# A change to a kernel

A Trainium2 kernel in raw Bass. Each change is traced through the code before it is run; then its result is given, and at the end why.

## The inputs

The reference program's inputs, by name, type and shape:

~~~text
x: float32 [32, 64, 128, 128]
L0_conv_W_Q: float32 [8, 64, 8]
L0_conv_W_K: float32 [8, 64, 8]
L0_conv_W_V: float32 [8, 64, 8]
L0_conv_W_O: float32 [64, 64]
L0_conv_ffn1_w: float32 [64, 64]
L0_conv_ffn1_b: float32 [64]
L0_conv_ffn2_w: float32 [64, 64]
L0_conv_ffn2_b: float32 [64]
L0_conv_g1: float32 [64]
L0_conv_b1: float32 [64]
L0_conv_g2: float32 [64]
L0_conv_b2: float32 [64]
L1_conv_norm1_g: float32 [64]
L1_conv_norm1_b: float32 [64]
L1_conv_fgn_l1_w: float32 [32, 128]
L1_conv_fgn_dw_w: float32 [32, 1, 3, 3]
L1_conv_fgn_gc_w: float32 [32, 32]
L1_conv_fgn_gc_b: float32 [32]
L1_conv_fgn_head_w: float32 [1152, 32]
L1_conv_fgn_head_b: float32 [1152]
L1_conv_norm2_g: float32 [64]
L1_conv_norm2_b: float32 [64]
L1_conv_ffn1_w: float32 [128, 64]
L1_conv_ffn_dw_w: float32 [128, 1, 3, 3]
L1_conv_se1_w: float32 [32, 128]
L1_conv_se1_b: float32 [32]
L1_conv_se2_w: float32 [128, 32]
L1_conv_se2_b: float32 [128]
L1_conv_ffn2_w: float32 [64, 128]
L1_conv_ffn2_b: float32 [64]
~~~

## The kernel

This version passes the check below. Parts that the changes do not touch are left out, as marked.

~~~python
from contextlib import ExitStack
import concourse.bass as bass
from concourse import mybir
F32 = mybir.dt.float32
F32R = mybir.dt.float32r
ALU = mybir.AluOpType
ACT = mybir.ActivationFunctionType
X = mybir.AxisListType.X
P = 128
C = 64
H = W = 128
KX = W // 2 + 1
KG = 33
NH, HD = 8, 8
RPC = 4
CH = RPC * W
NCH = (H // 2) // RPC
NY = 32
FG = 32
NQ = 4
QY = H // NQ
KR = 5
NK = KX // KR
FN = KR * QY
T9 = 9
PI = 3.1415925025939941
HALF_PI = 1.5707963267948966
TINY = 1e-30
SET_LN_EXP = 6
SET_SIGMOID = 2
HEAD_W1H2, HEAD_B1, HEAD_B2, HEAD_W1H1, HEAD_W2H1 = 0, FG, FG + 1, 2 * FG, 3 * FG
HEAD_GROUPS = (HEAD_W1H2, HEAD_W1H1, HEAD_W2H1)
VECS = ["g1", "b1", "f1b", "f2b", "g2", "b2", "n1g", "n1b", "n2g", "n2b", "ob", "gcb", "se2b",
        "se1b", "gate_mul", "gate_add", "minus_b2", "eps", "half_pi", "three", "tiny_mag", "tiny", "minus4", "se2b3", "f2c"]
NLOADED = VECS.index("eps")
def build(nc, x, vec, tabs, wqkv, wo, f1t, f2, l1t, dwt, gct, head, head_b, w1t, d9, se1t, se2t, w2t, ones, out):
    n_img = x.shape[0]
    ctx = ExitStack()
    with ctx:
        def sb(name, n, parts=P, dtype=F32):
            return ctx.enter_context(nc.sbuf_tensor(name, [parts, n], dtype))
        def sem(name):
            return ctx.enter_context(nc.semaphore(name))
        TB = sb("tables", 3 * P + 130 + 3 * 256 + P)
        o = [0]
        def tab(n):
            o[0] += n
            return TB[:, o[0] - n:o[0]]
        IDN, CEN, ONE = tab(P), tab(P), tab(P)
        DFTW = tab(130)
        DRE, DIM = tab(256), tab(256)
        ICS = tab(256)
        IFW = tab(P)
        V = sb("vectors", len(VECS))
        WQ = sb("w_qkv", 3 * 2 * C)
        WO = sb("w_o", P)
        W1 = sb("w_ffn1", P)
        W2 = sb("w_ffn2", P)
        LW = sb("w_local", NQ * P)
        DW = sb("w_dw", T9)
        GC = sb("w_gate", P)
        HW = sb("w_head", T9 * P)
        NEGI = sb("neg_identity", P, dtype=F32R)
        CW1 = sb("w_conv1", T9 * P, dtype=F32R)
        CW2 = sb("w_conv2", T9 * P, dtype=F32R)
        PR = sb("parts", T9 * P + 2 * FN + 4 * FN, dtype=F32R)
        SE1 = sb("w_se1", FG)
        SE2 = sb("w_se2", P, FG)
        WF = sb("w_out", 2 * P)
        SM = sb("small", 64)
        XC = sb("x_chan", NCH * CH)
        AR = sb("arena", 35844)
        PS = ctx.enter_context(nc.psum_tensor("ps", [P, 8, 512], F32))
        def vec_of(name, parts=P):
            i = VECS.index(name)
            return V[0:parts, i:i + 1]
        def area(off, n):
            return AR[:, off:off + n]
        XP1 = area(0, 8192)
        o[0] = 8192
        def part(n):
            o[0] += n
            return area(o[0] - n, n)
        PROD = part(RPC * 2 * 512)
        PV = [part(RPC * 2 * 512) for _ in range(2)]
        QS = [part(RPC * 384) for _ in range(2)]
        XN = [part(CH) for _ in range(4)]
        SC, EX, PB, OS, Y0, Y1 = (part(CH) for _ in range(6))
        SQ = [part(CH) for _ in range(3)]
        RS = [part(CH) for _ in range(3)]
        XH = [part(CH) for _ in range(3)]
        XT = part(CH)
        MX, SU, RI = part(C), part(C), part(C)
        AF = area(8192, 2 * KG * P)
        RE, IM, MG, TT = (area(16640 + i * KG * H, KG * H) for i in range(4))
        MPW = H + 2
        MP = area(0, (KX + 2) * MPW)
        LPW = QY + 2
        LP = area(8710, (KX + 2) * LPW)
        AC, UU = area(31200, KX * QY), area(13068, KX * QY)
        LOC = area(16640, NQ * KX * QY)
        HWG = PR[:, 0:T9 * P]
        MXF = [PR[:, T9 * P + i * FN:T9 * P + (i + 1) * FN] for i in range(2)]
        LOCP = [PR[:, T9 * P + (2 + i) * FN:T9 * P + (3 + i) * FN] for i in range(4)]
        FMP = area(24960, KX * H)
        PD = [area(8710 + i * T9 * FN, T9 * FN) for i in range(4)]
        EE = [area(14470, T9 * FN), area(33280, T9 * FN)]
        DEN = [area(15910 + i * FN, FN) for i in range(2)]
        RDN = [area(34720 + i * FN, FN) for i in range(4)]
        LSUM, GMUL = SM[:, 40:45], SM[:, 45:46]
        FM2, FP2 = area(0, KG * H), area(4224, KG * H)
        SN, CO = area(8448, KG * H), area(12672, KG * H)
        ZA, ZB = area(16896, C * P), area(25088, C * P)
        BF = area(0, C * P)
        XPW = W + 2
        XP = area(0, (H + 2) * XPW)
        HID = area(16900, H * W)
        o[0] = 33284
        SQE = part(CH)
        RSE = SQE
        XNE = [part(CH) for _ in range(2)]
        XW = [PR[:, i * 6 * XPW:(i + 1) * 6 * XPW] for i in range(2)]
        UE = [part(CH) for _ in range(2)]
        OB = [area(i * CH, CH) for i in range(4)]
        WS = area(4 * CH, 2 * P)
        SUMH = SM[:, 8:8 + NY]
# ... lines 127 to 129 left out
        WN = area((2 * T9 + 1) * P, P)
# ... lines 131 to 171 left out
        s_probs = sem("s_probs")
        s_dft_w_made = sem("s_dft_w_made")
        s_dft_h_made = sem("s_dft_h_made")
        s_mag_squared = sem("s_mag_squared")
        s_re_copied = sem("s_re_copied")
        s_im_copied = sem("s_im_copied")
        s_re_square = sem("s_re_square")
        s_im_square = sem("s_im_square")
        s_im_square_last = sem("s_im_square_last")
        s_mag_ln = sem("s_mag_ln")
        s_mag = sem("s_mag")
        s_im_abs = sem("s_im_abs")
        s_phase_den_ln = sem("s_phase_den_ln")
        s_im_factor = sem("s_im_factor")
        s_im_factor_last = sem("s_im_factor_last")
        s_phase_den = sem("s_phase_den")
        s_mag_done = sem("s_mag_done")
        s_mag_done_last = sem("s_mag_done_last")
        s_half_tan = sem("s_half_tan")
        s_half_angle = sem("s_half_angle")
        s_phase_den_inv = sem("s_phase_den_inv")
        s_im_sign = sem("s_im_sign")
        s_borders_zeroed = sem("s_borders_zeroed")
        s_phase_done = sem("s_phase_done")
        s_spectrum_padded = sem("s_spectrum_padded")
        s_local_copied = sem("s_local_copied")
        s_local_made = sem("s_local_made")
        s_local_sum = sem("s_local_sum")
        s_gate_logit = sem("s_gate_logit")
        s_dw_taps = sem("s_dw_taps")
        s_local_relu3 = sem("s_local_relu3")
        s_gate = sem("s_gate")
        s_local_swish = sem("s_local_swish")
        s_head_in_part1 = sem("s_head_in_part1")
        s_head_in_made = sem("s_head_in_made")
        s_rows_part1 = sem("s_rows_part1")
        s_rows_made = sem("s_rows_made")
        s_gate_factor = sem("s_gate_factor")
        s_head_part1 = sem("s_head_part1")
        s_head_gated = sem("s_head_gated")
        s_filt_logits = sem("s_filt_logits")
        s_filt_shifted = sem("s_filt_shifted")
        s_filtered = sem("s_filtered")
        s_filt_weighted = sem("s_filt_weighted")
        s_filt_max = sem("s_filt_max")
        s_filt_exp = sem("s_filt_exp")
        s_filt_sum_inv = sem("s_filt_sum_inv")
        s_filt_sum = sem("s_filt_sum")
        s_filt_products = sem("s_filt_products")
        s_filt_ln = sem("s_filt_ln")
        s_im_made = sem("s_im_made")
        s_re_made = sem("s_re_made")
        s_spec_transposed = sem("s_spec_transposed")
        s_idft_h_made = sem("s_idft_h_made")
        s_x2_done = sem("s_x2_done")
# ... lines 227 to 238 left out
        s_hidden_sum = sem("s_hidden_sum")
        s_se1_made = sem("s_se1_made")
        s_se1_relu = sem("s_se1_relu")
        s_se2_made = sem("s_se2_made")
        s_w_out_scaled = sem("s_w_out_scaled")
        s_projected = sem("s_projected")
        s_out_ready = sem("s_out_ready")
        s_conv_relu3 = sem("s_conv_relu3")
        s_ln4 = sem("s_ln4")
        s_rstd4 = sem("s_rstd4")
        s_normed4 = sem("s_normed4")
        s_se2_relu = sem("s_se2_relu")
        s_se_gate = sem("s_se_gate")
        s_weights_zeroed = sem("s_weights_zeroed")
        s_weights_loaded = sem("s_weights_loaded")
        s_weights_made = sem("s_weights_made")
        s_vec_constants = sem("s_vec_constants")
        s_ffn2_folded = sem("s_ffn2_folded")
        s_dft_w_copied = [sem(f"s_dft_w_copied{i}") for i in range(2)]
        s_idft_h_copied = [sem(f"s_idft_h_copied{i}") for i in range(2)]
        s_spec_copied = [sem(f"s_spec_copied{i}") for i in range(2)]
        s_rows_moved = [sem(f"s_rows_moved{i}") for i in range(4)]
        s_written = [sem(f"s_written{i}") for i in range(4)]
        s_x_loaded = [sem(f"s_x_loaded{i}") for i in range(2)]
        s_filtered_moved = [sem(f"s_filtered_moved{i}") for i in range(4)]
        s_local_moved = [sem(f"s_local_moved{i}") for i in range(2)]
        def bank(b, n=512, off=0):
            return PS[:, b, off:off + n]
        lay3 = lambda a, n: a.rearrange("p (a b) -> p a b", b=n)
        def later(n, least=1):
            return not isinstance(n, int) or n >= least
        SUM_FIRST, SUM_THEN = (0, 1), (2, 3)
        QKV_BANK = (2, 3, 0, 2)
        XFIRST = 2
        def a_pe(pe, im, k, u, live):
            qk, _, at, ff, nm, tr = live
            if qk:
                if isinstance(k, int) and k == 0:
                    pe.wait_ge(s_x_loaded[0], (im + 1) * (XFIRST * 32))
                if isinstance(k, int) and k == 2 * XFIRST:
                    pe.wait_ge(s_x_loaded[1], (im + 1) * ((NCH // 2 - XFIRST) * 32))
                if later(k):
                    pe.wait_ge(s_qkv_copied, im * (NCH * RPC) + RPC * k)
                pe.matmul(bank(0), CEN, XC[:, bass.ds(k * CH, CH)], start=True, stop=True).then_inc(s_centred1, 1)
            if ff:
                pe.wait_ge(s_attn_relu, im * NCH + k - 2)
                pe.matmul(bank(5), W1[:, :], Y0, start=True, stop=True).then_inc(s_ffn1_made, 1)
            if qk:
                pe.wait_ge(s_square1, im * NCH + k + 1)
# ... lines 288 to 310 left out
            def sum_values(rows):
                pvv = PV[u % 2].rearrange("p (m r c) -> p r m c", r=RPC, m=NH)
                for r in rows:
                    for m in range(NH // 2):
                        i = pe.matmul(bank(4, W, r * W), pvv[:, r, m], IDN, start=(r == 0 and m == 0),
                                      stop=(r == RPC - 1 and m == NH // 2 - 1), skip_group_check=True)
                return i
# ... lines 318 to 345 left out
            if at:
# ... lines 347 to 350 left out
                pe.matmul(bank(5), IDN, XN[(u - 2) % 4], start=False, stop=True).then_inc(s_attn_projected, 1)
        def rstd(act, im, k, src, dst, var, last_read, ln, done):
            act.wait_ge(var, im * NCH + k + 1)
            if later(k):
                act.wait_ge(last_read, im * NCH + k)
            act.activation(dst, src, ACT.Ln, bias=vec_of("eps")).then_inc(ln, 1)
            act.wait_ge(ln, im * NCH + k + 1)
            act.activation(dst, dst, ACT.Exp, scale=-0.5).then_inc(done, 1)
        def a_act(act, im, k, u, live):
            qk, sm, at, ff, nm, tr = live
# ... lines 361 to 373 left out
            if tr:
                kk = k - 5
                act.wait_ge(s_transposed, im * NCH + kk + 1)
                dst = XP1.rearrange("p (s h c) -> p s h c", s=2, c=C)[:, :, bass.ds(kk * RPC, RPC), :]
                act.activation(dst, bank(5).rearrange("p (r s c) -> p s r c", r=RPC, s=2), ACT.Copy).then_inc(s_pixels_copied, 1)
            if qk:
                act.wait_ge(s_scaled1, im * NCH + k + 1)
                act.activation(XN[u % 4], XH[0], ACT.Identity, bias=vec_of("b1")).then_inc(s_normed1, 1)
            if sm:
                kk = k - 1
                act.wait_ge(s_scores_shifted, im * NCH + kk + 1)
                act.activation(EX, SC, ACT.Exp, scale=HD ** -0.5).then_inc(s_score_exp, 1)
            if ff:
                rstd(act, im, k - 3, bank(1), RS[1], s_var2, s_scaled2, s_ln2, s_rstd2)
            def take_qkv(rows):
                qsv = QS[u % 2].rearrange("p (j r c) -> p r j c", j=3, r=RPC)
                for r in rows:
                    act.wait_ge(s_qkv_made, im * (NCH * RPC) + RPC * k + r + 1)
                    act.activation(qsv[:, r], bank(QKV_BANK[r], 384).rearrange("p (j c) -> p j c", j=3),
                                   ACT.Copy).then_inc(s_qkv_copied, 1)
            if qk:
                if later(k, 2):
# ... lines 396 to 404 left out
            if at:
                act.wait_ge(s_attn_summed, im * NCH + k - 1)
                act.activation(OS, bank(4), ACT.Copy).then_inc(s_attn_copied, 1)
            if ff:
                act.wait_ge(s_centred3, im * NCH + k - 2)
# ... lines 410 to 413 left out
        def a_dve(dve, im, k, u, live):
            qk, sm, _, ff, nm, _ = live
            if sm:
# ... lines 417 to 419 left out
                if later(kk):
                    dve.wait_ge(s_score_exp, im * NCH + kk)
                dve.tensor_reduce(SC, lay3(PROD, HD), X, ALU.add).then_inc(s_scores, 1)
            if qk:
                dve.wait_ge(s_rstd1, im * NCH + k + 1)
# ... lines 425 to 441 left out
            if sm:
                kk = k - 1
                ex = lay3(EX, NH)
                dve.wait_ge(s_score_exp, im * NCH + kk + 1)
                dve.tensor_reduce(SU, ex, X, ALU.add).then_inc(s_exp_sum, 1)
                dve.wait_ge(s_exp_sum, im * NCH + kk + 1)
                dve.reciprocal(RI, SU).then_inc(s_exp_sum_inv, 1)
                dve.wait_ge(s_exp_sum_inv, im * NCH + kk + 1)
                if later(kk):
                    dve.wait_ge(s_pv_products, im * NCH + kk)
                dve.tensor_tensor(lay3(PB, NH), ex, RI.unsqueeze(2).broadcast_to([P, C, NH]), ALU.mult).then_inc(s_probs, 1)
            if ff:
                kk = k - 3
# ... lines 455 to 457 left out
                dve.scalar_tensor_tensor(out=XH[1], in0=bank(6), scalar=vec_of("f2c"), in1=RS[1],
                                         op0=ALU.add, op1=ALU.mult).then_inc(s_scaled2, 1)
                dve.wait_ge(s_scaled2, im * NCH + kk + 1)
                dve.scalar_tensor_tensor(out=XH[1], in0=XH[1], scalar=vec_of("g2"), in1=XC[:, bass.ds(kk * CH, CH)],
                                         op0=ALU.mult, op1=ALU.add).then_inc(s_residual_added, 1)
            if qk:
                q = QS[u % 2].rearrange("p (j g n d) -> p j g n d", j=3, g=2 * RPC, n=NH)
# ... lines 465 to 469 left out
                dve.tensor_tensor(pr, q[:, 0].unsqueeze(3).broadcast_to(shape),
                                  q[:, 1].unsqueeze(2).broadcast_to(shape), ALU.mult).then_inc(s_qk_products, 1)
        def a_pool(pool, im, k, u, live):
            if live[1]:
                kk = k - 1
                pool.wait_ge(s_probs, im * NCH + kk + 1)
                if later(kk, 2):
                    pool.wait_ge(s_attn_summed, im * NCH + kk - 1)
                v = QS[(u - 1) % 2].rearrange("p (j r s m d) -> p j r s m d", j=3, r=RPC, s=2, m=NH)[:, 2]
                pb = PB.rearrange("p (r s n m) -> p r s n m", r=RPC, s=2, n=NH)
# ... lines 480 to 485 left out
                i.then_inc(s_pv_products, 1)
                pool.wait_ge(s_pv_products, im * NCH + kk + 1)
                n = NH // 2 * CH
                pool.tensor_tensor(tile_[:, 0:n], tile_[:, 0:n], tile_[:, n:2 * n], ALU.add).then_inc(s_pv_halved, 1)
        def pipeline(eng, stage, im):
            live = lambda k: tuple(0 <= k - j < NCH for j in range(6))
            for k in range(8):
                stage(eng, im, k, k % 4, live(k))
            with eng.Fori(2, NCH // 4) as k4:
                for u in range(4):
                    stage(eng, im, k4 * 4 + u, u, (True,) * 6)
            for k in range(NCH, NCH + 5):
                stage(eng, im, k, k % 4, live(k))
# ... lines 499 to 501 left out
        ENDS = (NB2 // 2, NB2 - 2, NB2)
        NP = len(ENDS)
        PIECES = [(B2[a][0], sum(n for _, n in B2[a:b])) for a, b in zip((0,) + ENDS, ENDS)]
        af = AF.rearrange("p (r k m) -> p r k m", r=2, k=KG)
        afc = AF.rearrange("p (r k g c) -> p r k g c", r=2, k=KG, g=2)
        def piece(a, p):
            return a[:, PIECES[p][0] * H:(PIECES[p][0] + PIECES[p][1]) * H]
# ... lines 509 to 533 left out
        def b1_evac(eng, im, me, copy):
            for g, (c0, n) in enumerate(B1):
                if g % 2 == me:
                    eng.wait_ge(s_dft_w_made, im * NB1 + g + 1)
                    src = bank(g % 4, n * 130).rearrange("p (c r k) -> p r k c", c=n, r=2)
                    for h in range(2):
                        i = copy(afc[:, :, :, h, c0:c0 + n], src[:, :, 32 * h:32 * h + KG])
                    i.then_inc(s_dft_w_copied[me], 1)
        def b_act(act, im):
            b1_evac(act, im, 0, lambda o_, i_: act.activation(o_, i_, ACT.Copy))
            def power(dst, src, p, expo, bias, ready, ln, done):
                act.wait_ge(ready, im * NP + p + 1)
                act.activation(piece(dst, p), piece(src, p), ACT.Ln, bias=vec_of(bias)).then_inc(ln, 1)
                act.wait_ge(ln, im * NP + p + 1)
                act.activation(piece(dst, p), piece(dst, p), ACT.Exp, scale=expo).then_inc(done, 1)
            def magnitude(p):
                power(MG, MG, p, 0.5, "tiny", s_mag_squared, s_mag_ln, s_mag)
            def absolute(p):
                act.wait_ge(s_mag_squared, im * NP + p + 1)
                act.activation(piece(TT, p), piece(IM, p), ACT.Abs).then_inc(s_im_abs, 1)
            def inverse(p):
                power(TT, TT, p, -1.0, "tiny", s_phase_den, s_phase_den_ln, s_phase_den_inv)
            def re_square(p):
                act.wait_ge(s_re_copied, im * NB2 + ENDS[p])
                act.activation(piece(MG, p), piece(RE, p), ACT.Square).then_inc(s_re_square, 1)
            for g, (k0, n) in enumerate(B2):
                act.wait_ge(s_dft_h_made, im * NB2 + g + 1)
                act.activation(RE[:, k0 * H:(k0 + n) * H], bank(2 * (g % 4), n * H), ACT.Copy).then_inc(s_re_copied, 1)
                if g == ENDS[0] - 1:
                    re_square(0)
# ... lines 564 to 579 left out
            act.activation(piece(MG, 2), piece(MG, 2), ACT.Identity, bias=vec_of("tiny_mag")).then_inc(s_mag_done_last, 1)
            act.wait_ge(s_im_sign, (im + 1) * NP)
            act.activation(piece(IM, 2), piece(IM, 2), ACT.Copy, scale=-4.0).then_inc(s_im_factor_last, 1)
            for p in range(NP):
                act.wait_ge(s_half_tan, im * NP + p + 1)
                act.activation(piece(RE, p), piece(RE, p), ACT.Arctan).then_inc(s_half_angle, 1)
        def b_dve(dve, im):
            b1_evac(dve, im, 1, lambda o_, i_: dve.tensor_copy(o_, i_))
            def sums(p):
                dve.wait_ge(s_re_square, im * NP + p + 1)
                if p < NP - 1:
                    dve.wait_ge(s_im_square, im * (NP - 1) + p + 1)
                else:
                    dve.wait_ge(s_im_square_last, im + 1)
                dve.tensor_tensor(piece(MG, p), piece(MG, p), piece(TT, p), ALU.add).then_inc(s_mag_squared, 1)
            def denominator(p):
                dve.wait_ge(s_im_abs, im * NP + p + 1)
                dve.tensor_scalar(piece(IM, p), piece(IM, p), 0.0, 0.5, ALU.is_ge, ALU.subtract).then_inc(s_im_sign, 1)
                dve.wait_ge(s_mag, im * NP + p + 1)
                dve.tensor_tensor(piece(TT, p), piece(TT, p), piece(MG, p), ALU.add).then_inc(s_phase_den, 1)
            def half_tan(p):
                dve.wait_ge(s_phase_den_inv, im * NP + p + 1)
                dve.scalar_tensor_tensor(out=piece(RE, p), in0=piece(RE, p), scalar=TINY, in1=piece(TT, p),
                                         op0=ALU.add, op1=ALU.mult).then_inc(s_half_tan, 1)
            for g, (k0, n) in enumerate(B2):
                dve.wait_ge(s_dft_h_made, im * NB2 + g + 1)
                dve.tensor_copy(IM[:, k0 * H:(k0 + n) * H], bank(2 * (g % 4) + 1, n * H)).then_inc(s_im_copied, 1)
                if g == ENDS[0]:
                    sums(0)
# ... lines 609 to 618 left out
            dve.wait_ge(s_dft_h_made, (im + 1) * NB2)
            dve.memset(mp[:, 0:KX + 2:KX + 1, :], 0.0).then_inc(s_borders_zeroed, 1)
            dve.memset(mp[:, 1:KX + 1, 0:MPW:MPW - 1], 0.0).then_inc(s_borders_zeroed, 1)
            dve.memset(lp[:, 0:KX + 2:KX + 1, :], 0.0).then_inc(s_borders_zeroed, 1)
            for p in range(NP):
                dve.wait_ge(s_half_angle, im * NP + p + 1)
                if p < NP - 1:
                    dve.wait_ge(s_im_factor, im * (NP - 1) + p + 1)
                else:
                    dve.wait_ge(s_im_factor_last, im + 1)
                dve.scalar_tensor_tensor(out=piece(RE, p), in0=piece(RE, p), scalar=0.5 * HALF_PI, in1=piece(IM, p),
                                         op0=ALU.subtract, op1=ALU.mult).then_inc(s_phase_done, 1)
        def b_pool(pool, im):
            whole = lambda name, p: vec_of(name).broadcast_to([P, PIECES[p][1] * H])
            for p in range(NP - 1):
                pool.wait_ge(s_im_copied, im * NB2 + ENDS[p])
                pool.tensor_tensor(piece(TT, p), piece(IM, p), piece(IM, p), ALU.mult).then_inc(s_im_square, 1)
            for p in range(NP - 1):
                pool.wait_ge(s_phase_den, im * NP + p + 1)
                pool.tensor_tensor(piece(MG, p), piece(MG, p), whole("tiny_mag", p), ALU.add).then_inc(s_mag_done, 1)
                pool.tensor_tensor(piece(IM, p), piece(IM, p), whole("minus4", p), ALU.mult).then_inc(s_im_factor, 1)
        mp = MP.rearrange("p (k y) -> p k y", y=MPW)
        lp = LP.rearrange("p (k y) -> p k y", y=LPW)
        xpv = XP.rearrange("p (r c) -> p r c", c=XPW)
        def b_sync(sp, im):
            sp.wait_ge(s_dft_h_made, (im + 1) * NB2)
            for lo, src in ((0, MG), (C, RE)):
                for p, (k0, n) in enumerate(PIECES):
                    if src is RE:
                        sp.wait_ge(s_phase_done, im * NP + p + 1)
                    elif p < NP - 1:
                        sp.wait_ge(s_mag_done, im * (NP - 1) + p + 1)
                    else:
                        sp.wait_ge(s_mag_done_last, im + 1)
                    v = lay3(src, H)
                    k1 = max(k0, 1)
                    sp.dma_start(mp[lo:lo + C, 1 + k0:1 + k0 + n, 1:1 + H], v[0:C, k0:k0 + n]).then_inc(s_spectrum_padded, 16)
                    sp.dma_start(mp[lo:lo + C, 33 + k1:33 + k0 + n, 1:1 + H], v[C:P, k1:k0 + n]).then_inc(s_spectrum_padded, 16)
        C1R = 13
        NC1 = KX // C1R
        def c_pe(pe, im):
            pe.wait_ge(s_spectrum_padded, (im + 1) * (64 * NP))
            pe.wait_ge(s_borders_zeroed, (im + 1) * 3)
            for g in range(NC1):
                if g >= 2:
                    pe.wait_ge(s_local_copied, im * NC1 + g - 1)
                for q in range(NQ):
                    i = pe.matmul(bank(g % 2, C1R * LPW), LW[:, q * P:(q + 1) * P],
                                  mp[:, 1 + g * C1R:1 + (g + 1) * C1R, q * QY:q * QY + LPW],
                                  start=(q == 0), stop=(q == NQ - 1))
                i.then_inc(s_local_made, 1)
            pe.wait_ge(s_local_sum, im + 1)
            pe.matmul(bank(2, 1), GC[:, :], SM[:, 0:1], start=True, stop=True).then_inc(s_gate_logit, 1)
        CUT = [0] + [C1R * (g + 1) - 1 for g in range(NC1 - 1)] + [KX]
        FIRST = 3
        def cut(a, g):
            return a[:, CUT[g] * QY:CUT[g + 1] * QY]
        def c_act(act, im):
            load_set(act, SET_SIGMOID)
            for g in range(NC1 + 1):
                if g < NC1:
                    act.wait_ge(s_local_made, im * NC1 + g + 1)
                    act.activation(lp[:, 1 + g * C1R:1 + (g + 1) * C1R], lay3(bank(g % 2, C1R * LPW), LPW),
                                   ACT.Copy).then_inc(s_local_copied, 1)
                if g >= 1:
                    act.wait_ge(s_dw_taps, (im * NC1 + g) * T9)
                    act.activation(cut(UU, g - 1), cut(AC, g - 1), ACT.Relu, bias=vec_of("three")).then_inc(s_local_relu3, 1)
            act.wait_ge(s_gate_logit, im + 1)
            act.activation(SM[:, 1:2], bank(2, 1), ACT.Sigmoid, bias=vec_of("gcb"),
                           scale=1.0 / (6 * KX * H)).then_inc(s_gate, 1)
            act.wait_ge(s_gate_factor, im + 1)
            act.activation(HWG, HW[:, :], ACT.Copy, scale=GMUL).then_inc(s_head_part1, 1)
        def c_dve(dve, im):
            dve.wait_ge(s_borders_zeroed, (im + 1) * 3)
            a3 = lay3(AC, QY)
            def swish(g):
                dve.wait_ge(s_local_relu3, im * NC1 + g + 1)
                dve.scalar_tensor_tensor(out=cut(AC, g), in0=cut(UU, g), scalar=6.0, in1=cut(AC, g), op0=ALU.min,
                                         op1=ALU.mult, accum_out=LSUM[:, g:g + 1]).then_inc(s_local_swish, 1)
            for g in range(NC1):
                dve.wait_ge(s_local_copied, im * NC1 + g + 1)
                k0, k1 = CUT[g], CUT[g + 1]
                for t in range(T9):
                    src = lp[:, k0 + t % 3:k1 + t % 3, t // 3:t // 3 + QY]
                    w = DW[:, t:t + 1]
                    if t == 0:
                        dve.tensor_scalar(a3[:, k0:k1], src, w, None, ALU.mult).then_inc(s_dw_taps, 1)
                    else:
                        dve.wait_ge(s_dw_taps, (im * NC1 + g) * T9 + t)
                        dve.scalar_tensor_tensor(out=a3[:, k0:k1], in0=src, scalar=w, in1=a3[:, k0:k1], op0=ALU.mult,
                                                 op1=ALU.add).then_inc(s_dw_taps, 1)
                if g >= 1:
                    swish(g - 1)
            swish(NC1 - 1)
            dve.wait_ge(s_local_swish, (im + 1) * NC1)
            dve.tensor_reduce(SM[:, 0:1], LSUM, X, ALU.add).then_inc(s_local_sum, 1)
            dve.wait_ge(s_gate, im + 1)
            dve.tensor_scalar(GMUL, SM[:, 1:2], vec_of("gate_mul"), vec_of("gate_add"), ALU.mult,
                              ALU.add).then_inc(s_gate_factor, 1)
            dve.wait_ge(s_head_part1, im + 1)
            r = slice(HEAD_W2H1, HEAD_W2H1 + FG)
            dve.scalar_tensor_tensor(out=HWG[r], in0=HW[r, :], scalar=SM[r, 45:46], in1=HWG[r],
                                     op0=ALU.mult, op1=ALU.subtract).then_inc(s_head_gated, 1)
        MOVES = (3 * NQ * 16 + 16, 3 * NQ * 16)
        def c_sync(sp, im):
            loc = LOC.rearrange("p (q k) -> p q k", q=NQ)
            for half, (g0, g1) in enumerate(((0, FIRST), (FIRST, NC1))):
                sp.wait_ge(s_local_swish, im * NC1 + g1)
                cols = slice(CUT[g0] * QY, CUT[g1] * QY)
                for q in range(NQ):
                    for row in HEAD_GROUPS:
                        sp.dma_start(loc[row:row + FG, q, cols],
                                     AC[q * FG:(q + 1) * FG, cols]).then_inc(s_local_moved[half], 16)
                if half == 0:
                    sp.dma_start(LOC[HEAD_B1:HEAD_B2 + 1, :], ones).then_inc(s_local_moved[0], 16)
        NF = NQ * NK
        def at(n_g, n_q, lag, full):
            if not full and not 0 <= n_g * NQ + n_q - lag < NF:
                return None
            g, q = n_g + (n_q - lag) // NQ, (n_q - lag) % NQ
            return g, q, g * NQ + q
        def logits(q):
            return PS[:, 3 * (q % 2):3 * (q % 2) + 3, 0:3 * FN].rearrange("p b (t n) -> p b t n", t=3)
        def head_in(g, q):
            return LOC.rearrange("p (q k) -> p q k", q=NQ)[:, q, bass.ds(g * FN, FN)]
        def d_pe(pe, im, g0, q0, full):
            if now := at(g0, q0, 1, full):
                _, q, n = now
# ... lines 747 to 770 left out
        def d_dve(dve, im, g0, q0, full):
# ... lines 772 to 785 left out
            if last := at(g0, q0, 2, full):
                _, q, n = last
                dve.wait_ge(s_filt_exp, im * NF + n + 1)
                if later(n, 2):
                    dve.wait_ge(s_filt_sum_inv, im * NF + n - 1)
                dve.tensor_reduce(DEN[q % 2], EE[q % 2].rearrange("p (t n) -> p n t", t=T9), X, ALU.add).then_inc(s_filt_sum, 1)
            if old := at(g0, q0, 4, full):
                g, q, n = old
                dve.wait_ge(s_filt_weighted, im * NF + n + 1)
                dve.wait_ge(s_filt_sum_inv, im * NF + n + 1)
                dst = lay3(FMP, H)[:, bass.ds(g * KR, KR), q * QY:(q + 1) * QY]
                dve.tensor_tensor(dst, lay3(bank(6 + q % 2, FN), QY), lay3(RDN[q], QY), ALU.mult).then_inc(s_filtered, 1)
        def d_act(act, im, g0, q0, full):
            if nxt := at(g0, q0, 0, full):
# ... lines 800 to 802 left out
                if later(n, 4):
                    act.wait_ge(s_filt_logits, im * NF + n - 3)
                act.activation(LOCP[q], head_in(g, q), ACT.Copy).then_inc(s_head_in_part1, 1)
            if now := at(g0, q0, 1, full):
                _, q, n = now
# ... lines 808 to 813 left out
            if last := at(g0, q0, 2, full):
# ... lines 815 to 819 left out
                act.wait_ge(s_filt_ln, im * NF + n + 1)
                act.activation(RDN[q], RDN[q], ACT.Exp, scale=-1.0).then_inc(s_filt_sum_inv, 1)
        def d_pool(pool, im, g0, q0, full):
            if now := at(g0, q0, 1, full):
                g, q, n = now
                pool.wait_ge(s_filt_exp, im * NF + n + 1)
                if later(n, 4):
                    pool.wait_ge(s_filt_weighted, im * NF + n - 3)
                for i in range(3):
                    e = EE[q % 2].rearrange("p (i j k y) -> p i j k y", i=3, j=3, k=KR)[:, i]
# ... lines 830 to 834 left out
        def filter_loop(eng, stage, im):
            for g in range(2):
                for q in range(NQ):
                    stage(eng, im, g, q, False)
            with eng.Fori(2, NK) as g:
                for q in range(NQ):
                    stage(eng, im, g, q, True)
            for q in range(4):
                stage(eng, im, NK, q, False)
        TG = [(0, 1)] + [(k, min(4, 32 - k)) for k in range(1, 32, 4)] + [(32, 1)]
        NT = 2 * len(TG)
        za, zb = (a.rearrange("p (c k) -> p c k", k=P) for a in (ZA, ZB))
        bfc = BF.rearrange("p (h s c) -> p s h c", h=H // 2, s=2)
        def dve_turn(n):
            return (n ^ 1) + 1
        HALVES = ((0, 17), (17, KG))
        def half(a, p):
            return a[:, HALVES[p][0] * H:HALVES[p][1] * H]
        def e_sync(sp, im):
            sp.wait_ge(s_filtered, (im + 1) * NF)
            f = lay3(FMP, H)
            for i, (src, dst) in enumerate(((f[C:P], FP2), (f[0:C], FM2))):
                for p, (k0, k1) in enumerate(HALVES):
                    for g in range(2):
                        sp.dma_start(lay3(dst, H)[g * C:(g + 1) * C, k0:k1],
                                     src[:, 32 * g + k0:32 * g + k1]).then_inc(s_filtered_moved[2 * i + p], 16)
        def e_pe(pe, im):
            n = 0
# ... lines 863 to 888 left out
            for k in range(NCH):
# ... lines 890 to 895 left out
                i.then_inc(s_idft_w_made, 1)
        def e_zcopy(im, me, eng, n, real, k0, m, emit):
            src = bank(n % 4, m * P).rearrange("p (t g c) -> p g c t", t=m, g=2)
            first = (real and me == 0) or (not real and me == 1)
# ... lines 900 to 909 left out
        def e_act(act, im):
# ... lines 911 to 913 left out
            for p in range(2):
                act.activation(half(CO, p), half(FP2, p), ACT.Abs).then_inc(s_angle_abs, 1)
                act.wait_ge(s_angle_abs, im * 2 + p + 1)
                act.activation(half(CO, p), half(CO, p), ACT.Sin, bias=vec_of("half_pi"), scale=-1.0).then_inc(s_cos_made, 1)
            n = 0
            for real in (False, True):
# ... lines 920 to 959 left out
        def convs(k):
            if isinstance(k, int):
                first = [(max(2 * k - 7, 0), k - 3)] if 3 <= k <= NCH + 3 else []
                second = [(2 * k - 6, k + 13)] if 4 <= k <= NCH + 2 else []
                return first, second
            return [(k * 2 - 7, k - 3)], [(k * 2 - 6, k + 13)]
        def first_bank(m, u):
            return 0 if isinstance(m, int) and m == 0 else (2 * u - 7) % 4
        def f_pe(pe, im):
            def conv(m, mu, y):
                if later(m, 4):
                    pe.wait_ge(s_hidden_done, im * NY + m - 3)
                pe.wait_ge(s_rows_made, im * NY + m + 1)
                for t in range(T9):
                    src = lay3(XW[mu % 2], XPW)[:, t // 3:t // 3 + 4, t % 3:t % 3 + W]
                    for w in (CW2, CW1):
                        i = pe.matmul(bank(2 + mu % 4), w[:, t * P:(t + 1) * P], src,
                                      start=(t == 0 and w is CW2), stop=(t == T9 - 1 and w is CW1))
                i.then_inc(s_conv_made, 1)
# ... lines 979 to 1005 left out
            def project(k, u):
                for h in range(2):
                    i = pe.matmul(bank(2 + u), WS[:, h * P:(h + 1) * P], HID[:, bass.ds(k * CH + h * (H * W // 2), CH)],
                                  start=(h == 0), stop=(h == 1))
                i.then_inc(s_projected, 1)
# ... lines 1011 to 1016 left out
        def f_act(act, im):
            def relu3(m, mu):
                act.wait_ge(s_conv_made, im * NY + m + 1)
                if later(m, 2):
                    act.wait_ge(s_hidden_done, im * NY + m - 1)
                act.activation(UE[mu % 2], bank(2 + mu % 4), ACT.Relu, bias=vec_of("three")).then_inc(s_conv_relu3, 1)
            def part1(m, mu, y):
                if later(m, 2):
                    act.wait_ge(s_conv_made, im * NY + m - 1)
                act.activation(lay3(XW[mu % 2], XPW), xpv[:, bass.ds(y * 4, 6), :], ACT.Copy).then_inc(s_rows_part1, 1)
            def moved(k, u, rnd):
                r = rnd - 1 if u < 1 else rnd
                act.wait_ge(s_rows_moved[(u - 1) % 4], (im * (NCH // 4) + r + 1) * 64)
            def step(k, u, rnd):
# ... lines 1031 to 1040 left out
                if norm:
                    act.wait_ge(s_var4, im * NCH + k + 1)
                    act.activation(RSE, bank(1), ACT.Ln, bias=vec_of("eps")).then_inc(s_ln4, 1)
                    act.wait_ge(s_ln4, im * NCH + k + 1)
                    act.activation(RSE, RSE, ACT.Exp, scale=-0.5).then_inc(s_rstd4, 1)
                    act.wait_ge(s_scaled4, im * NCH + k + 1)
                    act.activation(XNE[u % 2], XNE[u % 2], ACT.Identity, bias=vec_of("n2b")).then_inc(s_normed4, 1)
# ... lines 1048 to 1064 left out
            act.activation(SM[0:FG, 3:4], bank(6, 1)[0:FG], ACT.Relu, bias=vec_of("se1b", FG),
                           scale=1.0 / (6 * H * W)).then_inc(s_se1_relu, 1)
            act.wait_ge(s_se2_made, im + 1)
            act.activation(SM[:, 4:5], bank(6, 1, 8), ACT.Relu, bias=vec_of("se2b3")).then_inc(s_se2_relu, 1)
        def f_dve(dve, im):
            def swish(m, mu, y):
                dve.wait_ge(s_conv_relu3, im * NY + m + 1)
                dve.scalar_tensor_tensor(out=HID[:, bass.ds(y * CH, CH)], in0=UE[mu % 2], scalar=6.0,
                                         in1=bank(2 + mu % 4), op0=ALU.min, op1=ALU.mult,
                                         accum_out=SM[:, bass.ds(m + 8, 1)]).then_inc(s_hidden_done, 1)
            def part2(m, mu, y):
                hi = slice(C, P)
                dve.wait_ge(s_rows_part1, im * NY + m + 1)
                rows = lay3(XW[mu % 2], XPW)[hi]
                dve.tensor_tensor(rows, xpv[hi, bass.ds(y * 4, 6), :], rows, ALU.subtract).then_inc(s_rows_made, 1)
# ... lines 1080 to 1105 left out
            dve.wait_ge(s_hidden_done, (im + 1) * NY)
            dve.tensor_reduce(SM[:, 2:3], SUMH, X, ALU.add).then_inc(s_hidden_sum, 1)
            dve.wait_ge(s_se2_relu, im + 1)
            dve.tensor_scalar(SM[:, 5:6], SM[:, 4:5], 6.0, 1.0 / 36, ALU.min, ALU.mult).then_inc(s_se_gate, 1)
            dve.wait_ge(s_se_gate, im + 1)
            dve.tensor_scalar(WS, WF[:, :], SM[:, 5:6], None, ALU.mult).then_inc(s_w_out_scaled, 1)
            def add_out(k, u, j=0):
                dve.wait_ge(s_projected, im * NCH + k + 1)
                if not isinstance(k, int):
                    dve.wait_ge(s_written[u], (im * (NCH // 4) + j) * 32)
                dve.scalar_tensor_tensor(out=OB[u], in0=bank(2 + u), scalar=vec_of("ob"),
                                         in1=XC[:, bass.ds(k * CH, CH)], op0=ALU.add, op1=ALU.add).then_inc(s_out_ready, 1)
            for k in range(4):
                add_out(k, k)
# ... lines 1120 to 1122 left out
        def f_sync(sp, im, more):
            with sp.Fori(0, NCH // 4) as k4:
                for u in range(4):
# ... lines 1126 to 1128 left out
                    for h in range(2):
                        for to in range(2):
                            sp.dma_start(xpv[to * C:(to + 1) * C, bass.ds(k * RPC + h * (H // 2) + 1, RPC), 1:1 + W],
                                         lay3(XNE[u % 2][h * C:(h + 1) * C], W)).then_inc(s_rows_moved[u], 16)
            xo = out.rearrange("b c (s h) w -> b s c (h w)", s=2)
            def store(k, u):
                sp.wait_ge(s_out_ready, im * NCH + k + 1)
                for h in range(2):
                    sp.dma_start(xo[bass.ds(im, 1), h, :, bass.ds(k * CH, CH)].squeeze(0),
                                 OB[u][h * C:(h + 1) * C]).then_inc(s_written[u], 16)
# ... lines 1139 to 1155 left out
        def x_load(sp, im, j, group):
            for h in range(2):
                sp.dma_start(XC[h * C:(h + 1) * C, bass.ds(j * 2 * CH, 2 * CH)],
                             xi[bass.ds(im, 1), h, :, bass.ds(j * 2 * CH, 2 * CH)].squeeze(0)).then_inc(s_x_loaded[group], 16)
        def load_set(act, n):
            tables[0] += 1
            act.add_instruction(mybir.InstLoadActFuncSet(
                name=f"I-{900000 + tables[0]}", act_func_set_id=n, engine=mybir.EngineType.Activation,
                ins=[], outs=[]))
# ... lines 1165 to 1189 left out
        N_W = len(list(weight_loads())) * 16
        block = ctx.enter_context(nc.Block())
        @block.sync
        def _(sp):
            sp.wait_ge(s_weights_zeroed, 8)
            for dst, src in weight_loads():
                sp.dma_start(dst, src).then_inc(s_weights_loaded, 16)
            sp.wait_ge(s_weights_made, 9)
            for j in range(XFIRST):
                x_load(sp, 0, j, 0)
            with sp.Fori(XFIRST, NCH // 2) as j:
                x_load(sp, 0, j, 1)
            def image(im, more):
                b_sync(sp, im)
                c_sync(sp, im)
                e_sync(sp, im)
                f_sync(sp, im, more)
            if n_img > 1:
                with sp.Fori(0, n_img - 1) as im:
                    image(im, True)
            image(n_img - 1, False)
            for u in range(4):
                sp.wait_ge(s_written[u], n_img * NCH * 8)
        @block.gpsimd
        def _(pool):
            for t in (WQ, WO, W1, LW, WF, HW, GC):
                pool.memset(t[:, :], 0.0).then_inc(s_weights_zeroed, 1)
            pool.memset(WN, 0.0).then_inc(s_weights_zeroed, 1)
            for i, v in enumerate((1e-5, HALF_PI, 3.0, 1e-8, TINY, -4.0)):
                pool.memset(V[:, NLOADED + i:NLOADED + i + 1], v).then_inc(s_vec_constants, 1)
            with pool.Fori(0, n_img) as im:
                pipeline(pool, a_pool, im)
                b_pool(pool, im)
                filter_loop(pool, d_pool, im)
        @block.tensor
        def _(pe):
            pe.wait_ge(s_weights_loaded, N_W)
            pe.matmul(bank(0, P), WN, CEN, start=True, stop=True)
            pe.matmul(bank(0, 1, P), CEN, vec_of("f2b"), start=True, stop=True).then_inc(s_ffn2_folded, 1)
            pe.wait_ge(s_weights_made, 9)
            with pe.Fori(0, n_img) as im:
                pipeline(pe, a_pe, im)
                b_pe(pe, im)
                c_pe(pe, im)
                pe.wait_ge(s_head_gated, im + 1)
                filter_loop(pe, d_pe, im)
                e_pe(pe, im)
                f_pe(pe, im)
        @block.scalar
        def _(act):
            act.wait_ge(s_weights_loaded, N_W)
            act.wait_ge(s_vec_constants, 6)
            act.wait_ge(s_weights_made, 9)
            with act.Fori(0, n_img) as im:
                load_set(act, SET_LN_EXP)
                pipeline(act, a_act, im)
                b_act(act, im)
                c_act(act, im)
                load_set(act, SET_LN_EXP)
                act.wait_ge(s_local_moved[0], (im + 1) * MOVES[0])
                filter_loop(act, d_act, im)
                e_act(act, im)
                load_set(act, SET_LN_EXP)
                f_act(act, im)
        @block.vector
        def _(dve):
            dve.wait_ge(s_weights_loaded, N_W)
            dve.wait_ge(s_vec_constants, 6)
            taps = lambda a: a.rearrange("p (t k) -> p t k", t=T9)
            dve.tensor_tensor(taps(W9), W1D.unsqueeze(1).broadcast_to([P, T9, P]), taps(D9), ALU.mult).then_inc(s_weights_made, 1)
            dve.wait_ge(s_weights_made, 1)
            dve.tensor_copy(CW1[:, :], W9).then_inc(s_weights_made, 1)
            dve.wait_ge(s_weights_made, 2)
            dve.tensor_tensor(CW2[:, :], W9, CW1[:, :], ALU.subtract).then_inc(s_weights_made, 1)
            dve.tensor_scalar(vec_of("se2b3"), vec_of("se2b"), 3.0, None, ALU.add).then_inc(s_weights_made, 1)
            dve.tensor_scalar(NEGI[:, :], IDN, -1.0, None, ALU.mult).then_inc(s_weights_made, 1)
            r = slice(HEAD_B1, HEAD_B1 + FG)
            dve.tensor_copy(PR[r, 0:T9 * P], HW[r, :]).then_inc(s_weights_made, 1)
            dve.wait_ge(s_weights_made, 5 + 1)
            dve.scalar_tensor_tensor(out=HW[r, :], in0=PR[r, 0:T9 * P], scalar=vec_of("minus_b2")[r], in1=HW[r, :],
                                     op0=ALU.mult, op1=ALU.add).then_inc(s_weights_made, 1)
            dve.wait_ge(s_ffn2_folded, 1)
            dve.tensor_copy(W2[:, :], bank(0, P)).then_inc(s_weights_made, 1)
            dve.tensor_copy(vec_of("f2c"), bank(0, 1, P)).then_inc(s_weights_made, 1)
            with dve.Fori(0, n_img) as im:
                pipeline(dve, a_dve, im)
                b_dve(dve, im)
                c_dve(dve, im)
                dve.wait_ge(s_local_moved[0], (im + 1) * MOVES[0])
                filter_loop(dve, d_dve, im)
                e_dve(dve, im)
                f_dve(dve, im)
# ... lines 1282 to 1286 left out
    def trig(a, b, f):
        m = np.outer(a, b) % P
        t = f(2 * np.pi * np.arange(P) / P)
        t[np.abs(t) < 1e-12] = 0
        return t[m]
    cw, sw = trig(n, k, np.cos), trig(n, k, np.sin)
    ch, sh = trig(n, n, np.cos), trig(n, n, np.sin)
    mult = np.where((k == 0) | (k == KX - 1), 1.0, 2.0)[:, None]
# ... lines 1295 to 1297 left out
def kernel(**inputs):
# ... lines 1299 to 1304 left out
    twice = lambda v: np.tile(v, 2)
    def head_rows(v):
        rows = np.zeros(P, v.dtype)
        for row in HEAD_GROUPS:
            rows[row:row + FG] = v
        return rows
# ... lines 1311 to 1314 left out
    vec = np.stack([twice(l0("g1")), twice(l0("b1")), twice(l0("ffn1_b")), twice(l0("ffn2_b")), twice(l0("g2")),
                    twice(l0("b2")), twice(l1("norm1_g")), twice(l1("norm1_b")), twice(l1("norm2_g")),
                    twice(l1("norm2_b")), twice(l1("ffn2_b")), head_rows(l1("fgn_gc_b")), l1("se2_b"),
                    np.tile(l1("se1_b"), NQ), head_rows(np.full(FG, 1 / 6, np.float32)), bias_rows, minus_b2], 1)
# ... lines 1319 to 1340 left out
    args = [nc.dram_tensor(k, v.shape, mybir.dt.from_np(v.dtype), kind="ExternalInput").ap() for k, v in arrays.items()]
    out = nc.dram_tensor("out_dram", a["x"].shape, F32, kind="ExternalOutput").ap()
# ... lines 1343 to 1346 left out
~~~

## The check

Each version is built for the chip and then run in the instruction-level simulator with its race detector on. The run must end, and the outputs must be finite and agree with the reference within bounds. A version can fail by a data race, a semaphore race, a deadlock, NaN or inf, wrong values, a read of memory that it has not written, or a refusal by the build. The simulator fills memory that was never written with NaN and refuses most reads of bytes that still belong to an earlier tile.

## Change 1, to the kernel above

~~~diff
--- before.py
+++ after.py
@@ -97,6 +97,7 @@
         MP = area(0, (KX + 2) * MPW)
         LPW = QY + 2
         LP = area(8710, (KX + 2) * LPW)
+        AT = [[area(o_ + 448 * i, 448) for i in range(3)] for o_ in (10988, 15148)]
         AC, UU = area(31200, KX * QY), area(13068, KX * QY)
         LOC = area(16640, NQ * KX * QY)
         HWG = PR[:, 0:T9 * P]
@@ -193,12 +194,14 @@
         s_im_sign = sem("s_im_sign")
         s_borders_zeroed = sem("s_borders_zeroed")
         s_phase_done = sem("s_phase_done")
-        s_spectrum_padded = sem("s_spectrum_padded")
         s_local_copied = sem("s_local_copied")
         s_local_made = sem("s_local_made")
         s_local_sum = sem("s_local_sum")
         s_gate_logit = sem("s_gate_logit")
         s_dw_taps = sem("s_dw_taps")
+        s_act_taps = sem("s_act_taps")
+        s_taps_paired = sem("s_taps_paired")
+        s_taps_summed = sem("s_taps_summed")
         s_local_relu3 = sem("s_local_relu3")
         s_gate = sem("s_gate")
         s_local_swish = sem("s_local_swish")
@@ -260,6 +263,7 @@
         s_rows_moved = [sem(f"s_rows_moved{i}") for i in range(4)]
         s_written = [sem(f"s_written{i}") for i in range(4)]
         s_x_loaded = [sem(f"s_x_loaded{i}") for i in range(2)]
+        s_spectrum_padded = [sem(f"s_spectrum_padded{i}") for i in range(3)]
         s_filtered_moved = [sem(f"s_filtered_moved{i}") for i in range(4)]
         s_local_moved = [sem(f"s_local_moved{i}") for i in range(2)]
         def bank(b, n=512, off=0):
@@ -652,14 +656,15 @@
                         sp.wait_ge(s_mag_done_last, im + 1)
                     v = lay3(src, H)
                     k1 = max(k0, 1)
-                    sp.dma_start(mp[lo:lo + C, 1 + k0:1 + k0 + n, 1:1 + H], v[0:C, k0:k0 + n]).then_inc(s_spectrum_padded, 16)
-                    sp.dma_start(mp[lo:lo + C, 33 + k1:33 + k0 + n, 1:1 + H], v[C:P, k1:k0 + n]).then_inc(s_spectrum_padded, 16)
+                    sp.dma_start(mp[lo:lo + C, 1 + k0:1 + k0 + n, 1:1 + H], v[0:C, k0:k0 + n]).then_inc(s_spectrum_padded[p], 16)
+                    sp.dma_start(mp[lo:lo + C, 33 + k1:33 + k0 + n, 1:1 + H], v[C:P, k1:k0 + n]).then_inc(s_spectrum_padded[p], 16)
         C1R = 13
         NC1 = KX // C1R
         def c_pe(pe, im):
-            pe.wait_ge(s_spectrum_padded, (im + 1) * (64 * NP))
             pe.wait_ge(s_borders_zeroed, (im + 1) * 3)
             for g in range(NC1):
+                if g < NP:
+                    pe.wait_ge(s_spectrum_padded[g], (im + 1) * 64)
                 if g >= 2:
                     pe.wait_ge(s_local_copied, im * NC1 + g - 1)
                 for q in range(NQ):
@@ -673,15 +678,31 @@
         FIRST = 3
         def cut(a, g):
             return a[:, CUT[g] * QY:CUT[g + 1] * QY]
+        HELPED = (6, 7, 8)
+        N_DVE = T9 - len(HELPED)
+        def dw_src(g, t):
+            return lp[:, CUT[g] + t % 3:CUT[g + 1] + t % 3, t // 3:t // 3 + QY]
+        def dw_count(im, g, n=None):
+            each = T9 + (NC1 - 1) * N_DVE
+            if g == 0:
+                return im * each + (T9 if n is None else n)
+            return im * each + T9 + (g - 1) * N_DVE + (N_DVE if n is None else n)
         def c_act(act, im):
             load_set(act, SET_SIGMOID)
+            a_taps = lambda a, g: a[:, 0:(CUT[g + 1] - CUT[g]) * QY]
             for g in range(NC1 + 1):
                 if g < NC1:
                     act.wait_ge(s_local_made, im * NC1 + g + 1)
                     act.activation(lp[:, 1 + g * C1R:1 + (g + 1) * C1R], lay3(bank(g % 2, C1R * LPW), LPW),
                                    ACT.Copy).then_inc(s_local_copied, 1)
+                if 1 <= g < NC1:
+                    if g >= 3:
+                        act.wait_ge(s_dw_taps, dw_count(im, g - 2))
+                    for j, t in enumerate(HELPED):
+                        i = act.activation(lay3(a_taps(AT[g % 2][j], g), QY), dw_src(g, t), ACT.Copy, scale=DW[:, t:t + 1])
+                    i.then_inc(s_act_taps, 1)
                 if g >= 1:
-                    act.wait_ge(s_dw_taps, (im * NC1 + g) * T9)
+                    act.wait_ge(s_dw_taps, dw_count(im, g - 1))
                     act.activation(cut(UU, g - 1), cut(AC, g - 1), ACT.Relu, bias=vec_of("three")).then_inc(s_local_relu3, 1)
             act.wait_ge(s_gate_logit, im + 1)
             act.activation(SM[:, 1:2], bank(2, 1), ACT.Sigmoid, bias=vec_of("gcb"),
@@ -697,16 +718,20 @@
                                          op1=ALU.mult, accum_out=LSUM[:, g:g + 1]).then_inc(s_local_swish, 1)
             for g in range(NC1):
                 dve.wait_ge(s_local_copied, im * NC1 + g + 1)
-                k0, k1 = CUT[g], CUT[g + 1]
-                for t in range(T9):
-                    src = lp[:, k0 + t % 3:k1 + t % 3, t // 3:t // 3 + QY]
+                out_ = a3[:, CUT[g]:CUT[g + 1]]
+                for t in range(T9 if g == 0 else N_DVE):
                     w = DW[:, t:t + 1]
+                    if t == 0 and g == 0:
+                        dve.tensor_scalar(out_, dw_src(g, t), w, None, ALU.mult).then_inc(s_dw_taps, 1)
+                        continue
                     if t == 0:
-                        dve.tensor_scalar(a3[:, k0:k1], src, w, None, ALU.mult).then_inc(s_dw_taps, 1)
+                        dve.wait_ge(s_taps_summed, im * (NC1 - 1) + g)
+                        acc = lay3(AT[g % 2][0][:, 0:(CUT[g + 1] - CUT[g]) * QY], QY)
                     else:
-                        dve.wait_ge(s_dw_taps, (im * NC1 + g) * T9 + t)
-                        dve.scalar_tensor_tensor(out=a3[:, k0:k1], in0=src, scalar=w, in1=a3[:, k0:k1], op0=ALU.mult,
-                                                 op1=ALU.add).then_inc(s_dw_taps, 1)
+                        dve.wait_ge(s_dw_taps, dw_count(im, g, t))
+                        acc = out_
+                    dve.scalar_tensor_tensor(out=out_, in0=dw_src(g, t), scalar=w, in1=acc, op0=ALU.mult,
+                                             op1=ALU.add).then_inc(s_dw_taps, 1)
                 if g >= 1:
                     swish(g - 1)
             swish(NC1 - 1)
@@ -719,6 +744,14 @@
             r = slice(HEAD_W2H1, HEAD_W2H1 + FG)
             dve.scalar_tensor_tensor(out=HWG[r], in0=HW[r, :], scalar=SM[r, 45:46], in1=HWG[r],
                                      op0=ALU.mult, op1=ALU.subtract).then_inc(s_head_gated, 1)
+        def c_pool(pool, im):
+            for g in range(1, NC1):
+                pool.wait_ge(s_act_taps, im * (NC1 - 1) + g)
+                n = (CUT[g + 1] - CUT[g]) * QY
+                a, b, c = (t[:, 0:n] for t in AT[g % 2])
+                pool.tensor_tensor(a, a, b, ALU.add).then_inc(s_taps_paired, 1)
+                pool.wait_ge(s_taps_paired, im * (NC1 - 1) + g)
+                pool.tensor_tensor(a, a, c, ALU.add).then_inc(s_taps_summed, 1)
         MOVES = (3 * NQ * 16 + 16, 3 * NQ * 16)
         def c_sync(sp, im):
             loc = LOC.rearrange("p (q k) -> p q k", q=NQ)
@@ -1220,6 +1253,7 @@
             with pool.Fori(0, n_img) as im:
                 pipeline(pool, a_pool, im)
                 b_pool(pool, im)
+                c_pool(pool, im)
                 filter_loop(pool, d_pool, im)
         @block.tensor
         def _(pe):
~~~

### Trace

1. Hunks in order.
 - `AT` adds two sets of three 448-column buffers in AR, at 10988 and 15148.
 - The scalar `s_spectrum_padded` goes; `s_act_taps`, `s_taps_paired` and `s_taps_summed` come in, and `s_spectrum_padded` becomes a list of three.
 - `b_sync` increments `s_spectrum_padded[p]`.
 - `c_pe` drops the one full wait and waits for piece g before group g, for g < 3.
 - `HELPED`, `N_DVE`, `dw_src` and `dw_count` are new.
 - `c_act` gains three scaled copies per group g = 1..4, from `lp` into `AT[g % 2]`.
 - `c_dve` runs nine taps for g = 0 and six for later groups, seeded from `AT[g % 2][0]`.
 - `c_pool` is new and adds the three buffers; the gpsimd block calls it.

2. Layout. KX*QY = 2080 and LPW = 34, so LP is 8710..10988 (67*34 = 2278). `AT[0]` is 10988..12332, UU is 13068..15148, `AT[1]` is 15148..16492, and LOC starts at 16640. CUT = [0, 12, 25, 38, 51, 65], so groups are 384, 416, 416, 416 and 448 columns wide. The widest slice is 448 and fits. Among the buffers of part c there is no overlap.

3. Do earlier users still hold the AT bytes? AF covers 8192..16640 and is read by the PE in part b. The first AT write follows `act.wait_ge(s_local_made, im * NC1 + g + 1)`, whose matmuls come after all of `b_pe`. The Trainium skill's tensor-engine page states that MATMULs start and complete in program order, so those AF reads are over.
 Later users in part d: PD (8710..14470), EE[0] (14470..15910) and DEN (15910..16230). ACT reaches part d only after `act.wait_ge(s_dw_taps, dw_count(im, 4))`. DVE's taps for g = 3 and 4 are then complete, and they waited for the pool sums. PD is filled by the pool after `s_filt_exp`, which follows from ACT. These bytes are ordered at both ends.

4. The removed full wait. Each piece gets two DMAs for each of two `lo` values: 4*16 = 64, matching `(im + 1) * 64`.
 Group 0 reads spectrum rows 0..12, group 1 rows 13..25, group 2 rows 26..38. Each piece fills k0..k0+n and also 32+k1 upward. By group 2 all three pieces are awaited, so groups 2 to 4 are covered. Groups 0 and 1 need piece 0 to reach row 12 and piece 1 to reach row 25. B2 is in left-out lines, so that cannot be settled here; it is not used as a fault.

5. What else did the full wait protect? Banks 0 and 1 held part b's results. `s_spectrum_padded[0]` reaches 64 only after the RE copy of piece 0, which waits for `s_phase_done`, hence for Arctan on piece 0. Before that, ACT passed `act.wait_ge(s_im_sign, (im + 1) * NP)`; the sums behind it waited for `s_re_square`, and that for `s_re_copied` at all groups. The bank reads are finished.
 LOC overlaps RE and IM. Its DMAs wait for three swishes, which need group 2, which needed all three pieces. The loss of the single wait is made good here too.

6. Counts in `dw_count`. One image is 9 + 4*6 = 33. Group 0 ends at 9, group 1 at 15, group 2 at 21, group 4 at 33. For g = 1, t = 3 the DVE waits for 9 + 3 = 12, exactly the increments before it. In image 1 the base is 33. The taps on DVE are 0..5 and on ACT 6..8, so all nine are added once.

7. Can the three engines block each other? ACT at g = 1 issues copy 1 and the three taps, then waits for 9. Pool makes its sums; DVE g = 1 receives `s_taps_summed` 1. DVE's `swish(0)` needs the Relu of group 0, issued by ACT at its g = 1 once 9 is reached. ACT at g = 3 waits for 15, which DVE reaches with copies 0 and 1 and the sum for g = 1, all earlier. At g = 4 it waits for 21 in the same way. The last Relu waits for 33. No cycle.

8. Reuse of `AT[g % 2]`. At g = 3 ACT overwrites `AT[1]`. It has waited for `dw_count(im, 1)`, so DVE has read the sum and the pool finished before that. The pool's second add waits for `s_taps_paired`, covering its own read after write. Operands are all SBUF fp32, and a [P, 1] scale is legal on ScalarE.

9. The new ACT reads of `lp`. Who writes those bytes? At g = 1:
 `act.activation(lp[:, 1 + g * C1R:1 + (g + 1) * C1R], ...).then_inc(s_local_copied, 1)` writes rows 14..26. The next instructions on that queue are
 `act.activation(lay3(a_taps(AT[g % 2][j], g), QY), dw_src(g, t), ACT.Copy, ...)`.
 With t = 6, `dw_src` is rows 12..24, with t = 7 rows 13..25, with t = 8 rows 14..26. Rows 14 and up are what the preceding activation writes, and 12 and 13 come from copy 0.
 Is there a wait between? Only `if g >= 3: act.wait_ge(s_dw_taps, dw_count(im, g - 2))` can stand there, and at g = 1 and 2 nothing does. DVE, reading the same rows, does wait: `dve.wait_ge(s_local_copied, im * NC1 + g + 1)`.

10. Does some other wait cover it at later trips? At g = 3 the wait is for 15, which DVE reaches after copy 1 only; copy 3 (rows 40..52) is read as rows 38..52 with nothing between. At g = 4 the wait for 21 reflects copy 2; copy 4 (rows 53..65) is read as rows 51..66 (row 66 is the zeroed border, ordered through `s_borders_zeroed` on the PE). So no trip is covered.

11. Does the ACT queue order it by itself? FIFO issue is not completion. The Trainium skill's vector-engine page reports same-engine reads after writes seen stale without a semaphore, including a ScalarE accumulator output used as the next op's `scale`, and says AWS's compiler treats such a read as needing a semaphore. The kernel follows that rule on ACT: `act.wait_ge(ln, ...)` stands between Ln and Exp on one buffer, and `act.wait_ge(s_angle_abs, ...)` between Abs and Sin. The new taps have no such wait, so copy g and tap 6 touch the same `lp` rows with nothing ordering them.

12. Weighing. The missing wait is met on every schedule at g = 1 of the first image, before any value is checked. The unseen piece boundaries could give a second data race of the same kind, and nothing else was found. The forecast is a data race reported on `lp` between ACT's Copy into it and ACT's first helper tap.

Verdict before the run: it fails with a data race (chance of passing: 7 in 100).

### Result

The version failed with a data race.

~~~text
RaceCondition: Single-core race (core 0)
READ(arena) without proper synchronization with prior op WRITE(arena) which is Activation instruction #392, but this READ is only synchronized with Activation instructions through #390.
Prior Instruction I-5213 : ACT Activation wait:S[s_local_made]>=R[Activation_tmp_5210] out=[dt.float32@arena_set+8744:[[35844, 128], [1, 442]]] in=[dt.float32@ps_set:[[4096, 128], [1, 442]], 0, 1, 0] func=ActivationFunctionType.Copy  update:S[s_local_copied]++1
Current Instruction I-5218 : ACT Activation out=[dt.float32@arena_set+15148:[[35844, 128], [1, 416]]] in=[dt.float32@arena_set+9120:[[35844, 128], [34, 13], [1, 32]], 0, dt.float32@w_dw_set+6:[[9, 128], [1, 1]], 0] func=ActivationFunctionType.Copy 
~~~

## Trying a fix

Step 9 found it: prior #392 writes from arena+8744, row 1, so it is copy 0; the reader starts at 9120, row 12, column 2, tap 6 of group 1. Synchronization reaches only #390. A wait for copies through g must precede the helper taps.

~~~diff
--- before.py
+++ after.py
@@ -697,4 +697,5 @@
                                    ACT.Copy).then_inc(s_local_copied, 1)
                 if 1 <= g < NC1:
+                    act.wait_ge(s_local_copied, im * NC1 + g + 1)
                     if g >= 3:
                         act.wait_ge(s_dw_taps, dw_count(im, g - 2))
~~~

At trip g the scalar queue has issued g + 1 copies in this image, so im * NC1 + g + 1 is reachable without another engine and covers both copies that the taps read. Row 66 comes through the border wait on the PE. Later copies increment after this wait, so no semaphore race should follow. The main remaining risk is the left-out B2, on which the per-piece waits depend; the printed buffer reuse and tap counts hold. Chance of passing: 88 in 100.

The patched version passed the check.

The run confirms that the wait before the helper taps ends the race and that the rest of change 1 passes in the simulator; the patched version was not run on a chip. The patch cures the fault and adds no excess order, since the taps of each helped group read rows of copy g. It gives up only the overlap of that copy's tail with them. No other printed place needs the same mend.

## Why change 1 failed

When ScalarE reads back SBUF bytes that it wrote, an explicit drain must stand between, or a wait that is met only after the write has completed, such as one on its own semaphore or on one of an engine that waited for it. Issue order does not count as one. The rule comes from the checker's message. Before the change only DVE read `lp`, behind `dve.wait_ge(s_local_copied, im * NC1 + g + 1)`. For the chip, the Trainium skill's VectorE page measures a stale ScalarE accumulator result, not a ScalarE copy read back through SBUF; whether this read is ever stale there was not run.

The trace in hindsight. Steps 9 to 11 decided it, and they hold. The reported pair is copy 0 against tap 6: step 9 had named rows 12 and 13 as copy 0's. Step 4 left the piece boundaries open because B2 is in left-out lines; the patched version keeps the per-piece waits, and the checker found no race there. The same pass supports steps 3, 5, 7 and 8 in the simulator only.

To carry over. When work that reads a buffer moves onto the engine that writes it, check that this engine drains in between or waits for the write's completion, on its own semaphore as the former reader did or through another engine that waited for it; issue order on ScalarE did not satisfy the checker here.
